# A change to a kernel

A Trainium2 kernel in raw Bass. Each change is traced through the code before it is run; then its result is given, and at the end why.

## The inputs

The reference program's inputs, by name, type and shape:

~~~text
x: float32 [8, 512, 512]
ctx_768: float32 [8, 77, 384]
L0_xattn_ln1_w: float32 [512]
L0_xattn_ln1_b: float32 [512]
L0_xattn_ln2_w: float32 [384]
L0_xattn_ln2_b: float32 [384]
L0_xattn_ln3_w: float32 [512]
L0_xattn_ln3_b: float32 [512]
L0_xattn_Wq: float32 [512, 512]
L0_xattn_Wkv: float32 [384, 1024]
L0_xattn_Wproj: float32 [512, 512]
L0_xattn_bproj: float32 [512]
L0_xattn_W1: float32 [512, 2048]
L0_xattn_b1: float32 [2048]
L0_xattn_W2: float32 [2048, 512]
L0_xattn_b2: float32 [512]
L1_xattn_ln1_g: float32 [512]
L1_xattn_ln1_b: float32 [512]
L1_xattn_ln2_g: float32 [512]
L1_xattn_ln2_b: float32 [512]
L1_xattn_ln3_g: float32 [512]
L1_xattn_ln3_b: float32 [512]
L1_xattn_sa_wq: float32 [512, 512]
L1_xattn_sa_bq: float32 [512]
L1_xattn_sa_wk: float32 [512, 512]
L1_xattn_sa_bk: float32 [512]
L1_xattn_sa_wv: float32 [512, 512]
L1_xattn_sa_bv: float32 [512]
L1_xattn_sa_wo: float32 [512, 512]
L1_xattn_sa_bo: float32 [512]
L1_xattn_ca_wq: float32 [512, 512]
L1_xattn_ca_bq: float32 [512]
L1_xattn_ca_wk: float32 [512, 384]
L1_xattn_ca_bk: float32 [512]
L1_xattn_ca_wv: float32 [512, 384]
L1_xattn_ca_bv: float32 [512]
L1_xattn_ca_wo: float32 [512, 512]
L1_xattn_ca_bo: float32 [512]
L1_xattn_mlp_w1: float32 [2048, 512]
L1_xattn_mlp_b1: float32 [2048]
L1_xattn_mlp_w2: float32 [512, 2048]
L1_xattn_mlp_b2: float32 [512]
~~~

## The kernel

This version passes the check below. Parts that the changes do not touch are left out, as marked.

~~~python
from contextlib import ExitStack
import numpy as np
import concourse.bass as bass
from concourse import mybir
F32 = mybir.dt.float32
F32R = mybir.dt.float32r
ACT = mybir.ActivationFunctionType
ALU = mybir.AluOpType
AX = mybir.AxisListType
P = 128
B, S, D = 8, 512, 512
L, CTX = 77, 384
H, HD = 16, 32
HID = 4 * D
KT = D // P
CT = CTX // P
TT = S // P
G = H // 4
# ... lines 19 to 33 left out
    def wait(self, eng, b, k, alone=None):
        v = b * (self.per * self.unit) + (k + 1) * self.unit
        if isinstance(v, int):
            if v > 0:
                eng.wait_ge(self.sem, v)
            return
        eng.wait_ge(self.sem, v)
        if alone is not None:
            eng.sem_inc(alone, 1)
    def up(self, instruction):
        instruction.then_inc(self.sem, self.unit)
class Names:
    pass
class Phase:
    def __init__(self, nc, ctx, name):
        self.nc, self.ctx, self.name, self.sems = nc, ctx, name, []
        self.passed = self.events("passed").sem
# ... lines 51 to 61 left out
def run(eng, pro, body):
    pro()
    body(0, False)
    with eng.Fori(1, B - 1) as b:
        body(b, False)
    body(B - 1, True)
def pairs(eng, pro, body):
# ... lines 69 to 71 left out
    with eng.Fori(1, B // 2 - 1) as i:
        for par in range(2):
            body(i * 2 + par, par, False)
    for par in range(2):
        body(B - 2 + par, par, par == 1)
def exists(b):
    return not isinstance(b, int) or 0 <= b < B
def static(b, value):
    return isinstance(b, int) and b == value
# ... lines 81 to 98 left out
def weight_staging(ph, slots, parts=1):
# ... lines 100 to 103 left out
    wt.full = [ph.events(f"w_full{i}", 1, 16 * parts) for i in range(len(slots))]
# ... lines 105 to 111 left out
def load_weights(sp, wt, first, end):
    for i in range(first, end):
        wt.lo.wait(sp, i - wt.ns, 0)
        at = 0
        for source in wt.chunks[i][0]:
# ... lines 117 to 120 left out
            sp.dma_start(slot, source).then_inc(wt.full[i % wt.ns].sem, 16)
# ... lines 122 to 129 left out
def token_buffers(ph, w, b, pars=1, temps=2, residual=None):
# ... lines 131 to 134 left out
    x.xs = ph.sb("xs", [P, TT, D])
# ... lines 136 to 144 left out
    x.xr = x.xs if residual is None else residual
    loads = 2 if residual is None else 1
    x.full = [ph.events(f"xs_full{t}", loads, 16) for t in range(TT)]
    x.stored = [ph.events(f"stored{t}", 1, 16) for t in range(TT)]
# ... lines 149 to 160 left out
    x.e_res = ph.events("res", TT)
    return x
def token_tiles(x):
    return x.rearrange("(b t p) d -> b t p d", b=B, p=P)
def ln_stats(nc, x, t):
    return nc.vector.bn_stats(x.stats[:, t, :], x.xs[:, t, :])
# ... lines 167 to 174 left out
def ln_normalise(nc, x, t):
    return nc.vector.tensor_scalar(x.xs[:, t, :], x.xs[:, t, :], x.mv[:, t, 0:1], x.rs[:, t:t + 1],
                                   ALU.subtract, ALU.mult)
def ln_transpose(nc, x, bank, c, ident):
    for t in range(TT):
        last = nc.tensor.transpose(bank[:, t * P:(t + 1) * P], x.xs[:, t, c * P:(c + 1) * P], ident)
# ... lines 181 to 193 left out
def feed_forward(nc, name, cst, x_in, x_out, ln_w, ln_b, w1, b1, w2, b2_row):
    with ExitStack() as ctx:
        ph = Phase(nc, ctx, name)
# ... lines 197 to 200 left out
        x_old, x_new = token_tiles(x_in), token_tiles(x_out)
# ... lines 202 to 206 left out
        T_bank, f1_bank, acc = ph.banks("T", 2), ph.banks("f1", 2), ph.banks("acc", 4)
# ... lines 208 to 216 left out
        def _(sp):
            def pro():
                for t in range(TT):
                    x.full[t].up(sp.dma_start(x.xs[:, t, :], x_old[0, t]))
                load_weights(sp, wt, 0, FIRST)
                x.bias_in.up(sp.dma_start(x.bias[:, :], b2_row.partition_broadcast(P)))
            def body(b, par, last):
                if not last:
                    if static(b, 0):
                        x.e_tr.wait(sp, 0, KT - 1)
                    for t in range(TT):
                        x.stored[t].wait(sp, b - 1, 0, ph.passed)
                        x.full[t].up(sp.dma_start(x.xs[:, t, :], x_old[b + 1, t]))
                if static(b, 0):
                    load_weights(sp, wt, FIRST, JT)
                x.e_tr.wait(sp, b if last else b + 1, KT - 1, ph.passed)
                for t in range(TT):
                    x.full[t].up(sp.dma_start(x.xs[:, t, :], x_old[b, t]))
                for t in range(TT):
                    x.e_res.wait(sp, b, t, ph.passed)
                    x.stored[t].up(sp.dma_start(x_new[b, t], x.xs[:, t, :]))
            pairs(sp, pro, body)
            for t in range(TT):
                x.stored[t].wait(sp, B - 1, 0)
        @block.tensor
        def _(pe):
            def T(n, c):
# ... lines 244 to 246 left out
            def F1(b, par, j):
                if static(b, 0):
# ... lines 249 to 257 left out
            def F2(b, j):
                e_gl.wait(pe, b, j)
                for t in range(TT):
                    if j == 0:
                        x.e_res.wait(pe, b, t - TT)
# ... lines 263 to 269 left out
            def pro():
                cst.wait_ident(pe)
                for c in range(KT):
                    T(0, c)
                F1(0, 0, 0)
            def body(b, par, last):
                for j in range(1, JT):
                    F1(b, par, j)
                    F2(b, j - 1)
                    if 8 <= j < 12 and not last:
                        T(b + 1, j - 8)
# ... lines 281 to 285 left out
        def _(act):
            def gelu(b, j):
# ... lines 288 to 293 left out
                elif j == 1:
# ... lines 295 to 298 left out
            def weights_hi(i):
                wt.full[i % wt.ns].wait(act, i // wt.ns, 0)
# ... lines 301 to 312 left out
            def body(b, par, last):
                for j in range(1, JT):
                    if static(b, 0) and j + 1 < JT:
# ... lines 316 to 323 left out
        def _(dve):
# ... lines 325 to 330 left out
            def stat(n, t):
                x.full[t].wait(dve, n, 0 if static(n, 0) else -1)
                x.e_st.up(ln_stats(nc, x, t))
            def aggregate(n):
                for t in range(TT):
                    x.e_st.wait(dve, n, t, ph.passed)
                    x.e_mv.up(ln_mean(nc, x, t))
            def normalise(n):
                x.e_rs.wait(dve, n, 0)
                for t in range(TT):
                    x.e_xn.up(ln_normalise(nc, x, t))
# ... lines 342 to 344 left out
            def pro():
                cst.wait_cols(dve)
                for t in range(TT):
                    stat(0, t)
                aggregate(0)
                normalise(0)
# ... lines 351 to 355 left out
            def body(b, par, last):
                for j in range(1, JT):
                    if static(b, 0) and j + 1 < JT:
                        weights_lo(j + 1)
                    lo(b, j)
                    if not last:
                        if 1 <= j < 5:
                            stat(b + 1, j - 1)
                        if j == 5:
                            aggregate(b + 1)
                        if j == 6:
                            normalise(b + 1)
# ... lines 368 to 371 left out
                for t in range(TT):
                    x.e_xb.wait(dve, b, t)
                    e_acc.wait(dve, b, t)
                    x.e_res.up(add_out(nc, x, acc[t], t))
            pairs(dve, pro, body)
        @block.gpsimd
        def _(pool):
            def layer_norm(n, par):
                x.e_mv.wait(pool, n, TT - 1, ph.passed)
# ... lines 381 to 385 left out
                    x.e_hh.wait(pool, n, c)
                    x.e_hl.up(ln_lo(nc, x, c, par))
            def pro():
                x.e_power.up(ln_power(nc, x))
                layer_norm(0, 0)
            def body(b, par, last):
                if not last:
                    layer_norm(b + 1, 1 - par)
                if static(b, 0):
                    x.bias_in.wait(pool, 0, 0)
                for t in range(TT):
                    x.full[t].wait(pool, b, 1 if last else 2)
                    x.e_xb.up(add_bias(nc, x, t))
            pairs(pool, pro, body)
def self_attention(nc, name, cst, x_in, x_out, ln_w, ln_b, wq, bq, wk, bk, wv, bv, wo, bo_row):
    with ExitStack() as ctx:
        ph = Phase(nc, ctx, name)
        W = {n: (ph.sb(f"{n}h", [P, KT, D], F32R), ph.sb(f"{n}l", [P, KT, D], F32R)) for n in ("wq", "wk", "wv", "wo")}
        stack = {n: ph.sb(f"stack_{n}", [P, 2, 4, S], F32R) for n in "qk"}
        parts = {n: ph.sb(f"parts_{n}", [P, 2, S], F32R) for n in "qk"}
        Vh, Vl = (ph.sb(n, [P, TT, D], F32R) for n in ("Vh", "Vl"))
        Vbh, Vbl = (ph.sb(n, [P, TT, 4, P], F32R) for n in ("Vbh", "Vbl"))
        Pr = ph.sb("Pr", [P, 2, TT, S])
        PTh, PTl = (ph.sb(n, [P, 2, S], F32R) for n in ("PTh", "PTl"))
        nmax, rsum, rinv = (ph.sb(n, [P, 2, TT]) for n in ("nmax", "rsum", "rinv"))
        bqs = ph.sb("bqs", [P, KT])
        oTh, oTl = ph.sb("oTh", [P, G, S], F32R), ph.sb("oTl", [P, G, S], F32R)
        x = token_buffers(ph, ln_w, ln_b, temps=1)
        x_old, x_new = token_tiles(x_in), token_tiles(x_out)
        wt = weight_staging(ph, [flat(Pr[:, i // 2, 2 * (i % 2):2 * (i % 2) + 2, :]) for i in range(4)])
        for n, w, scale in (("wq", wq, SCALE), ("wk", wk, 1.0), ("wv", wv, 1.0), ("wo", wo, 1.0)):
            add_matrix(wt, w, *W[n], scale)
        QK_CHUNKS, V_CHUNKS, CHUNKS = 4, 6, 8
        TILES = H * TT
        pj, s_bank, t_bank, o_bank = ph.banks("pj", 2), ph.banks("s", 3), ph.banks("t", 2), ph.banks("o", 1)[0]
        e_zero = ph.events("v_zero", 2)
        e_bqs = ph.events("bqs_set")
        e_v = ph.events("v", TT)
        e_vh, e_vl = ph.events("vh", TT), ph.events("vl", TT)
        e_vb = ph.events("vb", 2 * H)
        e_qk = ph.events("qk", 2 * G)
        e_qkh, e_qkl = ph.events("qkh", 2 * G), ph.events("qkl", 2 * G)
        e_stack = {n: ph.events(f"stack_{n}", G, 16 * 8) for n in "qk"}
        e_s = ph.events("s", TILES)
        e_mx = ph.events("mx", TILES)
        e_ex = ph.events("ex", TILES)
        e_ri = ph.events("ri", TILES // 2)
        e_pn = ph.events("pn", TILES)
        e_tp = ph.events("tp", TILES)
        e_ph, e_pl = ph.events("ph", TILES), ph.events("pl", TILES)
        e_pv = ph.events("pv", TILES)
        e_oh, e_ol = ph.events("oh", G), ph.events("ol", G)
        e_out = ph.events("out", TT)
# ... lines 439 to 452 stand in the diff
                if steps[-1] == v and kind in actions and exists(b + ahead):
                    actions[kind](b + ahead, *which)
        def tile(b, s):
            return (b, s) if s < TILES else (b + 1, s - TILES)
        block = ctx.enter_context(nc.Block())
        @block.sync
        def _(sp):
            def stacks(b, g):
                for i, n in enumerate("qk"):
                    e_qkl.wait(sp, b, 2 * g + i, ph.passed)
                    e_s.wait(sp, b, 4 * (g - 1) * TT - 1, ph.passed)
                    for j in range(4):
                        src = f32(parts[n][32 * j:32 * j + 32, :, :])
                        for half in range(2):
# ... lines 467 to 476 stand in the diff
                load_weights(sp, wt, 0, CHUNKS)
                x.bias_in.up(sp.dma_start(x.bias[:, :], bo_row.partition_broadcast(P)))
                stacks(0, 0)
            def body(b, last):
                stacks(b, 1)
# ... lines 482 to 499 stand in the diff
                        x.full[t].up(sp.dma_start(x.xs[:, t, :], x_old[b, t]))
                    stacks(b + 1, 0)
            run(sp, pro, body)
            for t in range(TT):
                x.stored[t].wait(sp, B - 1, 0)
        @block.tensor
        def _(pe):
            def T(n, c, _=0):
                x.e_xn.wait(pe, n, TT - 1)
                if c < 2:
                    e_qkl.wait(pe, n, c - 2)
                else:
                    x.e_hf.wait(pe, n, c - 2)
                x.e_tr.up(ln_transpose(nc, x, pj[c % 2], c, cst.ident[:, :]))
            def qk(b, g, i, c):
                if c:
                    pass
                elif g == 0:
# ... lines 518 to 525 stand in the diff
                gs = slice(g * P, (g + 1) * P)
                last = product(nc, pj[i][:, :], wh[:, c, gs], wl[:, c, gs], x.hTh[:, 0, c, :], x.hTl[:, 0, c, :],
                               c == 0, c == KT - 1)
                if c == KT - 1:
                    e_qk.up(last)
            def V(b, t, c):
                if c:
                    pass
                elif t < 2:
                    e_qkl.wait(pe, b, t)
                else:
                    e_vl.wait(pe, b, t - 2)
                ts = slice(t * P, (t + 1) * P)
                wh, wl = W["wv"]
                last = product(nc, pj[t % 2][:, :], x.hTh[:, 0, c, ts], x.hTl[:, 0, c, ts], wh[:, c, :], wl[:, c, :],
                               c == 0, c == KT - 1)
                if c == KT - 1:
                    e_v.up(last)
            def scores(b, s):
                h, qt = s // TT, s % TT
                g, j = h // 4, h % 4
                if qt == 0 and j == 0:
                    for n in "qk":
                        e_stack[n].wait(pe, b, g)
                e_ex.wait(pe, b, s_before(s))
                e_s.up(nc.tensor.matmul(s_bank[s % S_BANKS][:, :], stack["q"][:, g % 2, j, qt * P:(qt + 1) * P],
                                        stack["k"][:, g % 2, j, :], start=True, stop=True))
            def P_transposed(b, v):
                h, pair, kp = v // 4, v // 2 % 2, v % 2
                if kp == 0:
                    e_pn.wait(pe, b, v + 1)
                e_pl.wait(pe, b, v - 2)
                for k in range(2):
                    for q in range(2):
                        kt, qt = 2 * kp + k, 2 * pair + q
                        last = nc.tensor.transpose(t_bank[v % 2][:, (2 * k + q) * P:(2 * k + q + 1) * P],
                                                   Pr[:, h % 2, qt, kt * P:(kt + 1) * P], cst.ident[:, :])
                e_tp.up(last)
            def PV(b, v):
                h, pair, kp = v // 4, v // 2 % 2, v % 2
                g, j = h // 4, h % 4
                if v % 16 == 0:
                    e_ol.wait(pe, b, g - 1)
                for k in range(2):
                    kt, cols = 2 * kp + k, slice(2 * k * P, 2 * (k + 1) * P)
                    last = product(nc, o_bank[:, 2 * pair * P:2 * (pair + 1) * P], Vbh[:, kt, j, :], Vbl[:, kt, j, :],
                                   PTh[:, v % 2, cols], PTl[:, v % 2, cols], v % 16 == 0 and k == 0,
                                   v % 16 == 15 and k == 1)
                e_pv.up(last)
            def O(b, t, c):
                if t == 0 and c == 0:
# ... lines 577 to 588 stand in the diff
                               c == 0, c == KT - 1)
                if c == KT - 1:
                    e_out.up(last)
            def pro():
                cst.wait_ident(pe)
                for c in range(KT):
                    T(0, c)
                wt.lo.wait(pe, QK_CHUNKS - 1, 0)
                for i in range(2):
                    for c in range(KT):
                        qk(0, 0, i, c)
                wt.lo.wait(pe, V_CHUNKS - 1, 0)
                for t in range(TT):
                    for c in range(KT):
                        V(0, t, c)
                for s in range(LEAD):
                    scores(0, s)
                wt.lo.wait(pe, CHUNKS - 1, 0)
            def body(b, last):
                for v in range(TILES):
                    for (kind, ahead, *which), steps in JOBS:
# ... lines 610 to 622 stand in the diff
                        PV(b, v)
                    for t in range(TT):
                        for c in range(KT):
                            O(b, t, c)
            run(pe, pro, body)
        @block.scalar
        def _(act):
            def qk_hi(b, g, i):
                e_qk.wait(act, b, 2 * g + i)
                e_stack["qk"[i]].wait(act, b, g - 1)
                e_qkh.up(add_hi(nc, parts["qk"[i]][:, 0, :], pj[i][:, :], (bqs if i == 0 else bk)[:, g:g + 1]))
            def v_hi(b, t):
                e_v.wait(act, b, t)
                e_vb.wait(act, b, -1)
                e_vh.up(add_hi(nc, Vh[:, t, :], pj[t % 2][:, :], None))
            def exp(b, s):
                h, qt = s // TT, s % TT
                e_mx.wait(act, b, s)
                e_tp.wait(act, b, (s - 8) // 2 * 2 + 1)
                e_ex.up(nc.scalar.activation(Pr[:, h % 2, qt, :], s_bank[s % S_BANKS][:, :], ACT.Exp,
                                             bias=nmax[:, h % 2, qt:qt + 1], accum_out=rsum[:, h % 2, qt:qt + 1]))
            def p_hi(b, v):
                e_tp.wait(act, b, v)
                e_pv.wait(act, b, v - 2)
                e_ph.up(add_hi(nc, PTh[:, v % 2, :], t_bank[v % 2][:, :], None))
            def o_hi(b, g):
                e_pv.wait(act, b, (4 * g + 4) * TT - 1)
                e_out.wait(act, b, -1)
                e_oh.up(add_hi(nc, oTh[:, g, :], o_bank[:, :], bv[:, g:g + 1]))
            def whole(n, c):
                x.e_tr.wait(act, n, c)
                x.e_hl.wait(act, n, c - x.temps)
                x.e_hf.up(ln_whole(nc, x, pj[c % 2], c))
            def weights_hi(first, end):
                for i in range(first, end):
                    wt.full[i % wt.ns].wait(act, i // wt.ns, 0)
                    wt.hi.up(weight_hi(nc, wt, i))
            def pro():
                cst.wait_cols(act)
                weights_hi(0, QK_CHUNKS)
                for c in range(KT):
                    whole(0, c)
                e_bqs.wait(act, 0, 0)
                for i in range(2):
                    qk_hi(0, 0, i)
                weights_hi(QK_CHUNKS, CHUNKS)
                for t in range(TT):
                    v_hi(0, t)
                for s in range(LEAD):
                    exp(0, s)
            def body(b, last):
                for v in range(TILES):
                    if v == LAG and not static(b, 0):
                        o_hi(b - 1, G - 1)
                    elif v % 16 == LAG and v > LAG:
                        o_hi(b, v // 16 - 1)
                    jobs(b, v, {"qk": qk_hi, "T": whole, "V": v_hi})
                    p_hi(b, v)
                    if not (last and v + LEAD >= TILES):
                        exp(*tile(b, v + LEAD))
# ... lines 683 to 686 left out
        def _(dve):
            def qk_lo(b, g, i):
                e_qkh.wait(dve, b, 2 * g + i)
                n = "qk"[i]
                e_qkl.up(add_lo(nc, parts[n][:, 1, :], parts[n][:, 0, :], pj[i][:, :],
# ... lines 692 to 695 left out
            def maximum(b, s):
                h, qt = s // TT, s % TT
                e_s.wait(dve, b, s)
                e_mx.up(nc.vector.reduce_max(nmax[:, h % 2, qt:qt + 1], s_bank[s % S_BANKS][:, :], AX.X, negate=True))
# ... lines 700 to 703 left out
                    e_ri.up(nc.vector.reciprocal(rinv[:, h % 2, qt - 1:qt + 1], rsum[:, h % 2, qt - 1:qt + 1]))
            def p_lo(b, v):
                e_ph.wait(dve, b, v)
                e_pl.up(add_lo(nc, PTl[:, v % 2, :], PTh[:, v % 2, :], t_bank[v % 2][:, :], None))
            def o_lo(b, g):
                e_oh.wait(dve, b, g)
                e_ol.up(add_lo(nc, oTl[:, g, :], oTh[:, g, :], o_bank[:, :], bv[:, g:g + 1]))
            def stat(n, t):
                x.full[t].wait(dve, n, 0 if static(n, 0) else -1)
                x.e_st.up(ln_stats(nc, x, t))
            def aggregate(n):
                for t in range(TT):
                    x.e_st.wait(dve, n, t, ph.passed)
                    x.e_mv.up(ln_mean(nc, x, t))
            def normalise(n, t):
                x.e_rs.wait(dve, n, 0)
                x.e_xn.up(ln_normalise(nc, x, t))
            def hi(n, c):
                x.e_hf.wait(dve, n, c)
                x.e_hh.up(ln_hi(nc, x, c))
            def weights_lo(first, end):
                for i in range(first, end):
                    wt.hi.wait(dve, i, 0)
                    wt.lo.up(weight_lo(nc, wt, i))
            def add_output(b, t):
                x.e_xb.wait(dve, b, t)
                e_out.wait(dve, b, t)
                x.e_res.up(add_out(nc, x, pj[t % 2], t))
            def pro():
                cst.wait_cols(dve)
                e_bqs.up(nc.vector.tensor_scalar(bqs[:, :], bq, SCALE, None, ALU.mult))
                for t in range(TT):
                    stat(0, t)
                aggregate(0)
                for t in range(TT):
                    normalise(0, t)
                weights_lo(0, QK_CHUNKS)
                for c in range(KT):
                    hi(0, c)
                e_bqs.wait(dve, 0, 0)
                for i in range(2):
                    qk_lo(0, 0, i)
                weights_lo(QK_CHUNKS, CHUNKS)
                for t in range(TT):
                    v_lo(0, t)
                for s in range(LEAD):
                    maximum(0, s)
                    if s:
                        inverse(0, s - 1)
            def body(b, last):
                for v in range(TILES):
                    if v == LAG and not static(b, 0):
                        o_lo(b - 1, G - 1)
# ... lines 757 to 774 stand in the diff
                        add_output(b, t)
            run(dve, pro, body)
        @block.gpsimd
        def _(pool):
            def normal(b, s):
                h, qt = s // TT, s % TT
                if s % 2 == 0:
                    e_ri.wait(pool, b, s // 2, ph.passed)
                p = Pr[:, h % 2, qt, :]
                e_pn.up(nc.gpsimd.tensor_scalar(p, p, rinv[:, h % 2, qt:qt + 1], 0.0, ALU.mult, ALU.add))
            def lo(n, c):
                x.e_hh.wait(pool, n, c)
                x.e_hl.up(ln_lo(nc, x, c))
            def place_v(b, h):
                j = h % 4
                e_pv.wait(pool, b, (h - 4) * TT + TT - 1, ph.passed)
                if h == 0:
                    e_vl.wait(pool, b, TT - 1, ph.passed)
                for dst, src in ((Vbh, Vh), (Vbl, Vl)):
                    e_vb.up(nc.gpsimd.tensor_copy(dst[:, :, j, HD * j:HD * (j + 1)],
                                                  f32(src[:, :, HD * h:HD * (h + 1)])))
            def pro():
                x.e_power.up(ln_power(nc, x))
                x.e_mv.wait(pool, 0, TT - 1)
                x.e_ve.up(ln_eps(nc, x))
                x.e_power.wait(pool, 0, 0)
                x.e_ve.wait(pool, 0, 0)
                x.e_rs.up(ln_rsqrt(nc, x))
                for z in (Vbh, Vbl):
                    e_zero.up(nc.gpsimd.memset(f32(z[:, :, :, :]), 0.0))
                for c in range(KT):
                    x.e_hh.wait(pool, 0, c)
                    x.e_hl.up(ln_lo(nc, x, c))
                x.bias_in.wait(pool, 0, 0)
                e_zero.wait(pool, 0, 1)
                for h in range(3):
                    place_v(0, h)
                for s in range(LEAD - 2):
                    normal(0, s)
            def body(b, last):
                for v in range(TILES):
                    if v % 4 == 2 and v // 4 + 3 < H:
                        place_v(b, v // 4 + 3)
# ... lines 818 to 824 stand in the diff
                            x.e_rs.up(ln_rsqrt(nc, x))
                        jobs(b, v, {"T": lo})
                        if v >= TILES - 3:
                            place_v(b + 1, v - (TILES - 3))
                    if v in (48, 50, 52, 54):
                        x.full[(v - 48) // 2].wait(pool, b, 1 if last else 2)
                        x.e_xb.up(add_bias(nc, x, (v - 48) // 2))
            run(pool, pro, body)
def context_kv(nc, name, cst, ctx_in, ln, wk, bk, wv, Kh, Kl, V, later):
    with ExitStack() as ctx:
        ph = Phase(nc, ctx, name)
        N = B * L
        x = ph.sb("x", [L, B, CTX])
        cTh, cTl = ph.sb("cTh", [P, CT, N], F32R), ph.sb("cTl", [P, CT, N], F32R)
        tmp = ph.sb("tmp", [P, 2, GL])
        W = [(ph.sb(f"w{n}h", [P, CT, D], F32R), ph.sb(f"w{n}l", [P, CT, D], F32R)) for n in "kv"]
        wt = weight_staging(ph, [ph.sb(f"stage{i}", [P, CT * D]) for i in range(2)])
        for (wh, wl), w in zip(W, (wk, wv)):
            add_matrix(wt, w, wh, wl, rows=CT)
        stats, mv, ve, rs, power = (ph.sb(n, [L, B, k]) for n, k in
                                    (("stats", 6), ("mv", 2), ("ve", 1), ("rs", 1), ("power", 1)))
        banks = ph.banks("bank", 8)
        e_x = ph.events("x", 1, 16)
        e_st, e_mv, e_ve, e_rs, e_pw = (ph.events(n) for n in ("st", "mv", "ve", "rs", "pw"))
        e_xn = ph.events("xn")
        e_t = ph.events("t")
        e_hf = ph.events("hf")
        e_hh = ph.events("hh")
        e_hl = ph.events("hl")
        e_k = ph.events("k")
        e_kh, e_kc = ph.events("kh"), ph.events("kc")
        e_v, e_vc = ph.events("v"), ph.events("vc")
        tiles = [(half, c) for half in range(2) for c in range(CT)]
        keys = [(g, half) for g in range(G) for half in range(2)]
        NT, NK = len(tiles), len(keys)
        block = ctx.enter_context(nc.Block())
        @block.sync
        def _(sp):
            e_x.up(sp.dma_start(x[:, :, :], ctx_in.rearrange("b l d -> l b d")))
            load_weights(sp, wt, 0, 2)
            load_weights(sp, later, 0, len(later.chunks))
        @block.vector
        def _(dve):
            cst.wait_cols(dve)
            e_x.wait(dve, 0, 0)
            if ln:
                for b in range(B):
                    e_st.up(nc.vector.bn_stats(stats[:, b, :], x[:, b, :]))
                for b in range(B):
                    e_st.wait(dve, b, 0)
                    e_mv.up(nc.vector.bn_aggr(mv[:, b, :], stats[:, b, :]))
                e_rs.wait(dve, 0, 0)
                for b in range(B):
                    e_xn.up(nc.vector.tensor_scalar(x[:, b, :], x[:, b, :], mv[:, b, 0:1], rs[:, b, :],
# ... lines 879 to 881 left out
            for u, (half, c) in enumerate(tiles):
# ... lines 883 to 904 left out
        def _(pool):
            if ln:
                e_pw.up(nc.gpsimd.memset(power[:, :, :], -0.5))
                e_mv.wait(pool, B - 1, 0)
# ... lines 909 to 913 left out
        def _(act):
            cst.wait_cols(act)
            wt.full[0].wait(act, 0, 0)
            wt.hi.up(weight_hi(nc, wt, 0))
            for u, (half, c) in enumerate(tiles):
# ... lines 919 to 925 left out
            wt.full[1].wait(act, 0, 0)
            wt.hi.up(weight_hi(nc, wt, 1))
            for u, (g, half) in enumerate(keys):
# ... lines 929 to 931 left out
                if u % 2:
                    i = u // 2
                    later.full[i % later.ns].wait(act, i // later.ns, 0)
                    later.hi.up(weight_hi(nc, later, i))
            for b in range(B):
                e_v.wait(act, b, 0)
                e_vc.up(nc.scalar.activation(V[:, b, :], banks[(NT + NK + b) % 8][0:L, :], ACT.Copy))
        @block.tensor
        def _(pe):
            cst.wait_ident(pe)
            e_x.wait(pe, 0, 0)
            if ln:
                e_xn.wait(pe, B - 1, 0)
            for u, (half, c) in enumerate(tiles):
# ... lines 946 to 957 left out
            for b in range(B):
# ... lines 959 to 964 left out
def cross_attention(nc, name, cst, x_in, x_out, ctx_in, ln_w, ln_b, ctx_ln, wq, bq, wk, bk, wv, bv, wo, bo_row):
    with ExitStack() as ctx:
        ph = Phase(nc, ctx, name)
        Kh, Kl = (ph.sb(n, [P, G, B * L], F32R) for n in ("Kh", "Kl"))
        Vall = ph.sb("Vall", [L, B, D])
# ... lines 970 to 984 left out
        x_old, x_new = token_tiles(x_in), token_tiles(x_out)
        TILES = G * TT
# ... lines 987 to 994 left out
        e_s = ph.events("s", TILES)
        e_mx = ph.events("mx", TILES)
        e_ex = ph.events("ex", TILES)
        e_ri = ph.events("ri", TILES)
        e_pn = ph.events("pn", TILES)
# ... lines 1000 to 1004 left out
        LEAD, LAG, S_BANKS = 8, 2, 2
        JOBS = {1: ("Q", 1, 0), 2: ("Q", 1, 1), 3: ("O", -1, 0), 4: ("O", -1, 1), 5: ("O", -1, 2), 6: ("O", -1, 3),
                8: ("Q", 1, 2), 10: ("Q", 1, 3), 11: ("T", 2, 0), 12: ("T", 2, 1), 13: ("T", 2, 2), 14: ("T", 2, 3)}
        def jobs(b, v, actions):
            if v in JOBS:
                kind, ahead, which = JOBS[v]
                if exists(b + ahead) and kind in actions:
                    actions[kind](b + ahead, which)
        def tile(b, s):
            return (b, s) if s < TILES else (b + 1, s - TILES)
        def has_tile(last, s):
            return s < TILES or not last
        block = ctx.enter_context(nc.Block())
        @block.sync
        def _(sp):
            def load(n, t):
                x.full[t].up(sp.dma_start(x.xs[:, t, :], x_old[n, t]))
            def load_again(b):
                for t in range(TT):
                    x.stored[t].wait(sp, b - 1, 0, ph.passed)
                    xr_full[t].up(sp.dma_start(x.xr[:, t, :], x_old[b, t]))
            def place_k(n, par):
                e_s.wait(sp, n - 2, TILES - 1, ph.passed)
                e_kb.wait(sp, n - 1, 0, ph.passed)
# ... lines 1029 to 1033 left out
            def store(b):
                for t in range(TT):
                    x.e_res.wait(sp, b, t, ph.passed)
                    x.stored[t].up(sp.dma_start(x_new[b, t], x.xr[:, t, :]))
# ... lines 1038 to 1048 left out
            def body(b, par, last):
                if exists(b + 2):
                    x.e_tr.wait(sp, b + 1, KT - 1, ph.passed)
                    for t in range(TT):
                        load(b + 2, t)
                if not static(b, 0):
                    store(b - 1)
# ... lines 1056 to 1059 left out
            store(B - 1)
            for t in range(TT):
                x.stored[t].wait(sp, B - 1, 0)
        @block.tensor
        def _(pe):
            def T(n, c):
# ... lines 1066 to 1071 left out
            def Q(n, g):
                if g < 2:
                    x.e_hl.wait(pe, n, KT - 1)
                elif static(n, 0) or static(n, 1):
                    e_ql.wait(pe, n, g - 2)
                else:
                    x.e_res.wait(pe, n - 2, g)
# ... lines 1079 to 1084 left out
            def scores(b, par, s):
                g, qt = s // TT, s % TT
                if qt == 0:
                    e_ql.wait(pe, b, g)
                if s == 0:
                    e_kb.wait(pe, b, 0)
                e_ex.wait(pe, b, s - S_BANKS)
                qs = slice(qt * P, (qt + 1) * P)
                kh, kl = (k[:, par, g, :, :].rearrange("p j l -> p (j l)") for k in (Kbh, Kbl))
                e_s.up(product(nc, s_bank[s % S_BANKS][:, 0:GL], qTh[:, g, qs], qTl[:, g, qs], kh, kl, True, True))
# ... lines 1095 to 1111 left out
            def O(b, t):
                if t == 0:
                    e_ol.wait(pe, b, G - 1)
                if t >= 2:
                    x.e_res.wait(pe, b, t - 2)
                elif exists(b + 2):
                    e_ql.wait(pe, b + 2, t)
                elif exists(b + 1):
                    e_ql.wait(pe, b + 1, 2 + t)
                else:
                    x.e_res.wait(pe, b - 1, 2 + t)
# ... lines 1123 to 1128 left out
            def pro():
                for c in range(KT):
                    T(0, c)
                for g in range(G):
                    Q(0, g)
                for s in range(LEAD):
                    scores(0, 0, s)
                for c in range(KT):
                    T(1, c)
            def body(b, par, last):
                for v in range(H):
                    jobs(b, v, {"Q": Q, "O": O, "T": T})
                    if has_tile(last, v + LEAD):
                        n, s = tile(b, v + LEAD)
                        scores(n, par if s >= LEAD else 1 - par, s)
# ... lines 1144 to 1146 left out
                    elif not static(b, 0):
                        PV(b - 1, v - LAG + H)
                if last:
                    for h in range(H - LAG, H):
                        PV(b, h)
                    for t in range(TT):
                        O(b, t)
            pairs(pe, pro, body)
        @block.scalar
        def _(act):
# ... lines 1157 to 1180 left out
            def pro():
# ... lines 1182 to 1187 left out
                for s in range(LEAD):
# ... lines 1189 to 1191 left out
            def body(b, par, last):
                for v in range(H):
                    if v == LAG and not static(b, 0):
                        o_hi(b - 1, G - 1)
                    elif v % 4 == LAG and v > LAG:
                        o_hi(b, v // 4 - 1)
                    jobs(b, v, {"Q": q_hi, "T": whole})
                    p_hi(b, v)
                    if has_tile(last, v + LEAD):
                        exp(*tile(b, v + LEAD))
# ... lines 1202 to 1205 left out
        def _(dve):
# ... lines 1207 to 1209 left out
            def maximum(b, s):
                e_s.wait(dve, b, s)
                e_mx.up(nc.vector.reduce_max(nmax[:, s // TT, s % TT, :], s_bank[s % S_BANKS][:, 0:GL]
                                             .rearrange("p (j l) -> p j l", j=4), AX.X, negate=True))
# ... lines 1214 to 1222 left out
            def stat(n, t):
                x.full[t].wait(dve, n, 0)
                x.e_st.up(ln_stats(nc, x, t))
            def aggregate(n):
                for t in range(TT):
                    x.e_st.wait(dve, n, t, ph.passed)
                    x.e_mv.up(ln_mean(nc, x, t))
            def normalise(n, t):
                x.e_rs.wait(dve, n, 0)
                x.e_xn.up(ln_normalise(nc, x, t))
# ... lines 1233 to 1235 left out
            def add_output(b, t):
                x.e_xb.wait(dve, b, t)
                e_out.wait(dve, b, t)
                x.e_res.up(add_out(nc, x, pj[t % 2], t))
            def layer_norm(n):
                for t in range(TT):
                    stat(n, t)
                aggregate(n)
                for t in range(TT):
                    normalise(n, t)
            def pro():
# ... lines 1247 to 1254 left out
                for s in range(LEAD):
                    maximum(0, s)
# ... lines 1257 to 1261 left out
            def body(b, par, last):
                for v in range(H):
                    if v == LAG and not static(b, 0):
                        o_lo(b - 1, G - 1)
                    elif v % 4 == LAG and v > LAG:
                        o_lo(b, v // 4 - 1)
                    jobs(b, v, {"Q": q_lo, "O": add_output, "T": hi})
                    if has_tile(last, v + LEAD):
                        maximum(*tile(b, v + LEAD))
                    p_lo(b, v)
                    if has_tile(last, v + LEAD - 1):
                        inverse(*tile(b, v + LEAD - 1))
                    if exists(b + 2):
                        if 1 <= v < 5:
                            stat(b + 2, v - 1)
                        if v == 5:
                            aggregate(b + 2)
                        if 7 <= v < 11:
                            normalise(b + 2, v - 7)
# ... lines 1281 to 1286 left out
        def _(pool):
            def place_v(n, g, before):
                src = Vall[:, n, P * g:P * (g + 1)].rearrange("p (j d) -> p j d", j=4)
                if before:
                    e_pn.wait(pool, *before, ph.passed)
                e_pv.wait(pool, n - 1, 4 * g + 3, ph.passed)
                e_vb.up(nc.gpsimd.tensor_copy(diagonal(Vbh[0:L, g, :, :]), src))
                e_vb.wait(pool, n, 2 * g, ph.passed)
                e_vb.up(nc.gpsimd.tensor_tensor(diagonal(Vbl[0:L, g, :, :]), src, f32(diagonal(Vbh[0:L, g, :, :])),
                                                ALU.subtract))
                e_vb.wait(pool, n, 2 * g + 1, ph.passed)
            def normal(b, s):
                e_ri.wait(pool, b, s, ph.passed)
# ... lines 1300 to 1302 left out
            def rsqrt(n):
                x.e_mv.wait(pool, n, TT - 1, ph.passed)
# ... lines 1305 to 1313 left out
            def pro():
# ... lines 1315 to 1327 left out
                for s in range(LEAD - 1):
# ... lines 1329 to 1333 left out
            def body(b, par, last):
                for v in range(H):
                    before = None
                    if has_tile(last, v + LEAD - 1):
                        before = tile(b, v + LEAD - 1)
# ... lines 1339 to 1341 left out
                    elif v % 4 == 2 and not last:
# ... lines 1343 to 1347 left out
                    jobs(b, v, {"T": lo})
# ... lines 1349 to 1372 left out
def program(nc, a, out):
    with ExitStack() as ctx:
        cst = Constants(nc, ctx, a["cols"])
        c = cst.col
        x = [a["x"]] + [nc.dram_tensor(f"x_{i}", (B * S, D), F32).ap() for i in range(1, 5)] + [out]
# ... lines 1378 to 1389 left out
def kernel(**inputs):
# ... lines 1391 to 1393 left out
    arrays = {
        "x": v["x"].reshape(B * S, D), "ctx": v["ctx_768"],
        "cols": np.concatenate([v[n].reshape(-1, P).T for n, _ in COLS], axis=1),
# ... lines 1397 to 1399 left out
        "L1_w1": v["L1_mlp_w1"].T, "L1_w2": v["L1_mlp_w2"].T,
    }
    for n in ("sa_wq", "sa_wk", "sa_wv", "sa_wo", "ca_wq", "ca_wk", "ca_wv", "ca_wo"):
        arrays[f"L1_{n}"] = v[f"L1_{n}"].T
# ... lines 1404 to 1407 left out
    out = nc.dram_tensor("out", (B * S, D), F32, kind="ExternalOutput").ap()
    program(nc, aps, out)
    r = run_bass_kernel_spmd(nc, [{f"in_{k}": w for k, w in arrays.items()}], core_ids=[0])
    return r.results[0]["out"].reshape(B, S, D)
~~~

## The check

Each version is built for the chip and then run in the instruction-level simulator with its race detector on. The run must end, and the outputs must be finite and agree with the reference within bounds. A version can fail by a data race, a semaphore race, a deadlock, NaN or inf, wrong values, a read of memory that it has not written, or a refusal by the build. The simulator fills memory that was never written with NaN and refuses most reads of bytes that still belong to an earlier tile. The race detector takes semaphore waits and drains, with what follows from them, as order. Queue order serves between TensorE's matmuls and transposes, except in the row-tile case below; on another engine it does not order a compute instruction's write after an earlier compute instruction's read, whatever the distance. It also counts as data races, when nothing orders them, two engines on one PSUM bank and 32-partition quadrant, reads included; two matmuls from different row tiles of one tiling mode into one bank and quadrant; and two Pool instructions in which different Q7 cores both read or both write the same 16 partitions, the cores being counted from each operand's start partition. A wait on an engine's compute instruction covers its earlier compute instructions. Most reads of SBUF or PSUM bytes last written under another tensor's name are refused, padding included.

## Change 1, to the kernel above

~~~diff
--- before.py
+++ after.py
@@ -439,14 +439,14 @@
         LEAD, LAG, S_BANKS = 6, 2, 3
         def s_before(s):
             return s - S_BANKS if s >= S_BANKS else (-1, -3, -2)[s]
-        JOBS = [(("qk", 0, 1, 0), [0, 1, 2, 2]), (("qk", 0, 1, 1), [2, 3, 4, 5]),
-                (("O", -1, 0), [6, 7, 7, 8]), (("O", -1, 1), [9, 10, 10, 11]),
-                (("O", -1, 2), [12, 13, 13, 14]), (("O", -1, 3), [15, 16, 16, 17]),
-                (("qk", 0, 2, 0), [18, 18, 18, 19]), (("qk", 0, 2, 1), [20, 21, 22, 23]),
-                (("qk", 0, 3, 0), [25, 27, 29, 31]), (("qk", 0, 3, 1), [33, 34, 34, 34]),
-                (("T", 1, 0), [35]), (("T", 1, 1), [37]), (("T", 1, 2), [39]), (("T", 1, 3), [41]),
-                (("qk", 1, 0, 0), [44, 45, 46, 47]), (("qk", 1, 0, 1), [48, 48, 49, 49]),
-                (("V", 1, 0), [50, 50, 50, 51]), (("V", 1, 1), [52, 53, 53, 54]),
+        JOBS = [(("qk", 0, 1, 0), [0, 1, 2, 2]), (("qk", 0, 1, 1), [2, 2, 3, 4]),
+                (("O", -1, 0), [5, 6, 6, 7]), (("O", -1, 1), [8, 9, 9, 10]),
+                (("qk", 0, 2, 0), [11, 12, 13, 14]), (("qk", 0, 2, 1), [15, 16, 17, 18]),
+                (("O", -1, 2), [18, 18, 18, 19]), (("O", -1, 3), [20, 21, 22, 23]),
+                (("qk", 0, 3, 0), [24, 25, 26, 27]), (("qk", 0, 3, 1), [30, 34, 34, 34]),
+                (("T", 1, 0), [36]), (("T", 1, 1), [38]), (("T", 1, 2), [40]), (("T", 1, 3), [42]),
+                (("qk", 1, 0, 0), [44, 45, 46, 46]), (("qk", 1, 0, 1), [47, 48, 49, 49]),
+                (("V", 1, 0), [50, 50, 50, 50]), (("V", 1, 1), [51, 52, 53, 54]),
                 (("V", 1, 2), [55, 56, 56, 57]), (("V", 1, 3), [58, 59, 59, 60])]
         def jobs(b, v, actions):
             for (kind, ahead, *which), steps in JOBS:
@@ -467,10 +467,14 @@
                             rows = src if n == "k" else src[:, half:half + 1, :].broadcast_to([HD, 2, S])
                             sp.dma_start(f32(stack[n][64 * half:64 * half + 64, g % 2, j, :]), rows)\
                               .then_inc(e_stack[n].sem, 16)
-            def store(b):
-                for t in range(TT):
+            def store(b, tiles):
+                for t in tiles:
                     x.e_res.wait(sp, b, t, ph.passed)
                     x.stored[t].up(sp.dma_start(x_new[b, t], x.xs[:, t, :]))
+            def load_next(b, tiles):
+                for t in tiles:
+                    x.stored[t].wait(sp, b - 1, 0, ph.passed)
+                    x.full[t].up(sp.dma_start(x.xs[:, t, :], x_old[b + 1, t]))
             def pro():
                 for t in range(TT):
                     x.full[t].up(sp.dma_start(x.xs[:, t, :], x_old[0, t]))
@@ -482,18 +486,20 @@
                 if static(b, 0):
                     x.e_tr.wait(sp, 0, KT - 1)
                 else:
-                    store(b - 1)
+                    store(b - 1, (0, 1))
                 if not last:
-                    for t in range(TT):
-                        x.stored[t].wait(sp, b - 1, 0, ph.passed)
-                        x.full[t].up(sp.dma_start(x.xs[:, t, :], x_old[b + 1, t]))
+                    load_next(b, (0, 1))
                 stacks(b, 2)
+                if not static(b, 0):
+                    store(b - 1, (2, 3))
+                if not last:
+                    load_next(b, (2, 3))
                 stacks(b, 3)
                 if last:
                     for t in range(TT):
                         x.stored[t].wait(sp, b - 1, 0)
                         x.full[t].up(sp.dma_start(x.xs[:, t, :], x_old[b, t]))
-                    store(b)
+                    store(b, range(TT))
                 else:
                     x.e_tr.wait(sp, b + 1, KT - 1, ph.passed)
                     for t in range(TT):
@@ -518,8 +524,8 @@
                     x.e_hl.wait(pe, b, KT - 1)
                 elif g == 1:
                     e_vl.wait(pe, b, 2 + i)
-                elif g == 2 and not static(b, 0):
-                    x.e_res.wait(pe, b - 1, 2 + i)
+                elif not static(b, 0):
+                    x.e_res.wait(pe, b - 1, 2 * (g - 2) + i)
                 else:
                     e_qkl.wait(pe, b, 2 * (g - 1) + i)
                 wh, wl = W["w" + "qk"[i]]
@@ -577,12 +583,12 @@
                     e_ol.wait(pe, b, G - 1)
                 if c:
                     pass
+                elif not static(b, B - 1):
+                    e_qkl.wait(pe, b + 1, 2 + t)
                 elif t >= 2:
                     x.e_res.wait(pe, b, t - 2)
-                elif static(b, B - 1):
+                else:
                     e_qkl.wait(pe, b, 6 + t)
-                else:
-                    e_qkl.wait(pe, b + 1, 2 + t)
                 ts = slice(t * P, (t + 1) * P)
                 wh, wl = W["wo"]
                 last = product(nc, pj[t % 2][:, :], oTh[:, c, ts], oTl[:, c, ts], wh[:, c, :], wl[:, c, :],
@@ -610,13 +616,16 @@
                         for c in range(len(steps)):
                             if steps[c] == v and exists(b + ahead):
                                 {"qk": qk, "O": O, "T": T, "V": V}[kind](b + ahead, *which, c)
-                    if not (last and v + LEAD >= TILES):
+                    ahead = not (last and v + LEAD >= TILES)
+                    if ahead and v + LEAD != TILES:
                         scores(*tile(b, v + LEAD))
                     P_transposed(b, v)
                     if v >= LAG:
                         PV(b, v - LAG)
                     elif not static(b, 0):
                         PV(b - 1, v - LAG + TILES)
+                    if ahead and v + LEAD == TILES:
+                        scores(b + 1, 0)
                 if last:
                     for v in range(TILES - LAG, TILES):
                         e_pl.wait(pe, b, v)
@@ -757,18 +766,22 @@
                     elif v % 16 == LAG and v > LAG:
                         o_lo(b, v // 16 - 1)
                     jobs(b, v, {"qk": qk_lo, "O": add_output, "T": hi, "V": v_lo})
-                    if not (last and v + LEAD >= TILES):
+                    ahead = not (last and v + LEAD >= TILES)
+                    if ahead and v + LEAD != TILES:
                         maximum(*tile(b, v + LEAD))
                     p_lo(b, v)
+                    if ahead and v + LEAD == TILES:
+                        maximum(b + 1, 0)
                     if not (last and v + LEAD - 1 >= TILES):
                         inverse(*tile(b, v + LEAD - 1))
                     if not last:
-                        if v in (20, 22, 24, 26):
-                            stat(b + 1, (v - 20) // 2)
-                        if v == 27:
+                        if 27 <= v < 31:
+                            stat(b + 1, v - 27)
+                        if v == 31:
                             aggregate(b + 1)
-                        if 29 <= v < 33:
-                            normalise(b + 1, v - 29)
+                        if 33 <= v < 36:
+                            for t in range(TT)[v - 33:v - 32] if v < 35 else (2, 3):
+                                normalise(b + 1, t)
                 if last:
                     o_lo(b, G - 1)
                     for t in range(TT):
@@ -818,7 +831,7 @@
                     if not (last and v + LEAD - 2 >= TILES):
                         normal(*tile(b, v + LEAD - 2))
                     if not last:
-                        if v == 27:
+                        if v == 31:
                             x.e_mv.wait(pool, b + 1, TT - 1, ph.passed)
                             x.e_ve.up(ln_eps(nc, x))
                             x.e_ve.wait(pool, b + 1, 0)
~~~

### Trace

1. The hunks, in the diff's order.
   - `JOBS`: the order and steps of the `pj[0]`/`pj[1]` jobs. O(-1,2) and O(-1,3) move from [12..14] and [15..17] to [18,18,18,19] and [20,21,22,23]; qk group 2 moves to [11..14] and [15..18]; qk 3, T, qk(+1,0) and V shift slightly.
   - `store` takes a tile list and `load_next` is new: `x.xs`, `x.stored`, `x.full`, `x.e_res`.
   - SP body: store and load split into tiles (0,1) before `stacks(b, 2)` and (2,3) after it.
   - `qk` on PE: waits of groups 2 and 3 on `e_res` of b-1.
   - `O` on PE: wait on `e_qkl` of b+1, index 2+t, for all t unless b is B-1.
   - PE body: at v = 58 `scores(b + 1, 0)` moves behind `PV`.
   - DVE body: at v = 58 `maximum(b + 1, 0)` moves behind `p_lo`. Stats go to 27..30, aggregate to 31, normalise to 33..35.
   - Pool body: epsilon and rsqrt go to v = 31.

2. Do the `pj` banks stay guarded in the new job order? In body b the order is qk1.0 (bank 0), qk1.1 (1), O0 (0), O1 (1), qk2.0 (0), qk2.1 (1), O2 (0), O3 (1), qk3.0 (0), qk3.1 (1), T0..T3.
   - O(b-1,0) waits `e_qkl.wait(pe, b + 1, 2 + t)`, which for the argument b-1 is event (b,2), the low part of qk1.0. O1 waits (b,3).
   - qk2.i waits `x.e_res.wait(pe, b - 1, 2 * (g - 2) + i)`, which is e_res(b-1,i), the reader of O0/O1.
   - O2 and O3 wait e_qkl (b,4) and (b,5), the low parts of qk2.0 and qk2.1.
   - qk3.i waits e_res(b-1,2+i). T0 and T1 wait `e_qkl.wait(pe, n, c - 2)`, the last two events of b.
   - For b = 0, groups 2 and 3 wait e_qkl(0, 2(g-1)+i), the previous user of the same bank.
   - At the tail O(B-1,0..1) waits e_qkl 6+t and O(B-1,2..3) waits e_res t-2.
   
   Each wait names the bank's previous reader, so the banks hold.

3. Does the SP split starve anything in body 0? `stacks(0, 1)` needs qkl 2 and 3 (v = 2, 4). `load_next(0, (0, 1))` follows e_tr(0,3) and waits stored for 0. `stacks(0, 2)` needs qkl 4 and 5 (v = 14, 18) and e_s(0,15), issued at v = 9. Tiles 2 and 3 load after that, and `stat(1, 2)` runs at v = 29. `x.full[t].wait(dve, 1, -1)` asks for 1·32+0 = 32, reached by the prologue load plus this load. The first group 2 score, s = 32, runs at v = 26, after v = 18. Group 3 (qkl 7 at v = 34) is first used by s = 48 at v = 42. Body 0 gets through these points.

4. Do the norm steps keep order? Aggregate at v = 31 on DVE and the Pool wait for e_mv at v = 31 are followed by normalise at 33: `range(TT)[0:1]`, then `[1:2]` at 34, then (2, 3) at 35. That is four tiles once each, before T at 36 waits `x.e_xn.wait(pe, n, TT - 1)`. This closes.

5. Does the swap at v = 58 make a cycle? PE issues P_transposed(b,58) and PV(b,56), then scores(b+1,0). ACT does p_hi(58) before exp(b+1,0), and DVE does p_lo(58) before maximum(b+1,0). The score waits `e_ex.wait(pe, b, s_before(s))` with index -1, all exps of b; ACT issued the last of these at v = 57. No engine needs the score before its own p part, so the three orders agree.

6. O2 and O3 moved later. Who waits for the end of O(b-1)? The unchanged ACT function has
   `e_pv.wait(act, b, (4 * g + 4) * TT - 1)` and `e_out.wait(act, b, -1)`, then writes `oTh[:, g, :]`.
   `e_out = ph.events("out", TT)` has 4 events per batch and unit 1. The wait value is b·4 + (-1+1)·1 = 4b: every O of batches up to b-1. It protects `oTh`, which O(b-1,t,c) reads for every t.
   ACT calls it by `elif v % 16 == LAG and v > LAG: o_hi(b, v // 16 - 1)`. With LAG = 2 the first call for batch b is o_hi(b,0) at v = 18.
   - b = 0: value 0, and `if v > 0` emits no wait. Body 0 passes this point.
   - b = 1, the first trip of `Fori(1, B - 1)`: `e_out` must be 4 before ACT leaves v = 18.

7. Where does PE raise `e_out` in body 1? `O` does `e_out.up(last)` only for c == KT-1 = 3. O(0,0) ends at v = 7, O(0,1) at v = 10, O(0,2) at v = 19 and O(0,3) at v = 23. Before the end of PE's v = 18 the count is therefore 2. In the earlier table these ended at 8, 11, 14 and 17, giving 4 before v = 18.

8. Can PE reach v = 23 without o_hi(1,0)? At v = 18 PE runs `PV(b, v - LAG)` = PV(1,16). There v % 16 == 0 and g = (16 // 4) // 4 = 1, so it executes `e_ol.wait(pe, b, g - 1)` = wait(1,0), value 1·4+1 = 5. The increments so far are the four of batch 0, the last being o_lo(0,3) at DVE v = 2 of body 1.
   The fifth comes from `o_lo(b, 0)` on DVE at v = 18, which first does `e_oh.wait(dve, b, g)`, value 5. That `e_oh` increment is the result of ACT's o_hi(1,0), which waits for e_out ≥ 4.
   The cycle is: PE at v = 18 waits e_ol 5; DVE waits e_oh 5; ACT waits e_out 4; the third and fourth `e_out` come from PE at v = 19 and v = 23, behind the PV at v = 18.

9. Could something else break the cycle? `e_ol.up` appears only in `o_lo`, `e_oh.up` only in `o_hi`, and `e_out.up` only in `O`. The ACT, DVE and PE calls at v = 18 are printed, and the diff leaves `o_hi`, `o_lo` and `PV` alone. PE matmuls start and complete in program order by the Trainium skill's "TensorE: Matmul & The Clock Gate" page; only weight loads are pulled ahead. A blocked wait ahead of O(0,2)'s last chunk therefore holds the rest.

10. Does a race come first? Up to v = 18 of body 1, the moved accesses are the `pj` jobs (step 2), loads and stores of xs tiles and the norms of body 0 (steps 3, 4), and the v = 58 swap (step 5). `store(0, (0, 1))` waits e_res per tile before reading xs, and `load_next` waits stored before overwriting it. Tiles 2 and 3 cannot be stored before the stall, since e_res(0,2) needs O2. Nothing unordered shows before it. The slice `range(TT)[v - 33:v - 32]` and the tuples are plain Python and add no operand form.

11. The only fault found is the circular wait of step 8. It is met in batch 1 on every schedule, because it comes from program order and counts rather than timing. The bank reuse, the split loads and the swapped score all close. The forecast is that self-attention stops for ever in the first loop trip, with PE, DVE and ACT waiting on one another.

Verdict before the run: it deadlocks (chance of passing: 3 in 100).

### Result

The version deadlocked.

~~~text
DeadlockException: Deadlock detected!
simulate(): machine quiescent with 25 timeline(s) still parked — deadlock:
  core 0 I-11200: parked on SemWait { wait: SyncWait { sync_type: semaphore, id: 138, ant_name: Some("L1sa_qkl"), wait_mode: sem_ge_reg, wait_value: None, wait_reg: Some("SP_tmp_11197") }, receive_overhead_ns: 0 }
  core 0 I-13008: parked on SemWait { wait: SyncWait { sync_type: semaphore, id: 151, ant_name: Some("L1sa_ol"), wait_mode: sem_ge_reg, wait_value: None, wait_reg: Some("PE_tmp_13005") }, receive_overhead_ns: 29 }
  core 0 I-15653: parked on SemWait { wait: SyncWait { sync_type: semaphore, id: 152, ant_name: Some("L1sa_out"), wait_mode: sem_ge_reg, wait_value: None, wait_reg: Some("Activation_tmp_15650") }, receive_overhead_ns: 8 }
[cut]
~~~

## Trying a fix

Step 8 found this cycle: PE I-13008 is parked on `L1sa_ol`, Activation I-15653 on `L1sa_out`; the SP wait on `L1sa_qkl` likely only follows. All four O jobs must end by v = 18, ahead of PV(b,16). Retiming supplies that in the new order.

~~~diff
--- before.py
+++ after.py
@@ -442,6 +442,6 @@
         JOBS = [(("qk", 0, 1, 0), [0, 1, 2, 2]), (("qk", 0, 1, 1), [2, 2, 3, 4]),
                 (("O", -1, 0), [5, 6, 6, 7]), (("O", -1, 1), [8, 9, 9, 10]),
-                (("qk", 0, 2, 0), [11, 12, 13, 14]), (("qk", 0, 2, 1), [15, 16, 17, 18]),
-                (("O", -1, 2), [18, 18, 18, 19]), (("O", -1, 3), [20, 21, 22, 23]),
+                (("qk", 0, 2, 0), [11, 11, 12, 12]), (("qk", 0, 2, 1), [13, 13, 14, 14]),
+                (("O", -1, 2), [15, 15, 16, 16]), (("O", -1, 3), [17, 17, 18, 18]),
                 (("qk", 0, 3, 0), [24, 25, 26, 27]), (("qk", 0, 3, 1), [30, 34, 34, 34]),
                 (("T", 1, 0), [36]), (("T", 1, 1), [38]), (("T", 1, 2), [40]), (("T", 1, 3), [42]),
~~~

PE runs its jobs before PV, so `e_out` reaches 4b before PE waits for `e_ol`. O2 and O3 wait for low parts issued at v = 12 and 14, and qk group 2 for results of v = 7 and 10, so no wait looks ahead. Bank order and every count stay as in the change. The remaining risk is a fault later in the batch, in the split loads or the swap at v = 58, that the deadlock hid. Chance of passing: 88 in 100.

The patched version passed the check.

The run confirms that the deadlock is gone and that no fault that the check finds lay behind it in the split loads, the norm steps or the swap at v = 58; the patched version was not run on a chip. The patch cures the fault: it adds no wait and keeps the new job order. It gives up the late places of O2 and O3 and the wider spacing of qk group 2, and leaves v = 19 to 23 without such jobs. None of these parts was tested alone.

## Why change 1 failed

The rule is in the code: all four O of b-1 must be issued on PE no later than its jobs of v = 18, because PV(b,16) at that step waits for `o_lo(b, 0)`, which follows `o_hi(b, 0)` and its wait for every O of b-1. Before the change the table itself kept the rule, by ending them at 8, 11, 14 and 17.

A chip would hang too: matmuls start and complete in program order, and ScalarE and VectorE queues are strict FIFO, as the Trainium skill's "TensorE: Matmul & The Clock Gate" page says. Not run there.

The trace in hindsight. The forecast was right, and steps 6 to 8 decided it; the recount agrees with them. The result names two of the cycle's three engines, PE and ACT; the DVE wait on `e_oh` is not among the printed lines. Step 10's claim that no race comes first fits the report. The reordered `pj` waits of step 2, the split loads of step 3, the norm steps of step 4 and the swap of step 5 all stay in the patched version and passed together over a full run, with qk group 2 and the last two O jobs at other steps than those traced.

To carry over. When a job table moves the last reader of a buffer (here `oTh`, read by O) to a later step, compare its new step with the step where another engine must overwrite that buffer and with the first wait in the reader's own queue that depends on that overwrite.
